# A change to a kernel

A Trainium2 kernel in raw Bass for eight cores. Each change is traced through the code before it is run; then its result is given, and at the end why.

## The inputs

The reference program's inputs, by name, type and shape, before any split over the cores:

~~~text
L0_attn_tokens: float32 [16, 2048, 1024]
L0_attn_norm_w: float32 [1024]
L0_attn_W_in: float32 [256, 1024]
L0_attn_b_in: float32 [256]
L0_attn_W_out: float32 [1024, 256]
L0_attn_b_out: float32 [1024]
L0_attn_W_skip: float32 [1024, 1024]
L0_attn_b_skip: float32 [1024]
L0_attn_log_decay: float32 [256]
L0_ffn_w1: float32 [4096, 1024]
L0_ffn_conv_w: float32 [4096, 1, 3]
L0_ffn_conv_b: float32 [4096]
L0_ffn_w2: float32 [1024, 4096]
L1_attn_wq: float32 [1024, 1024]
L1_attn_wk: float32 [1024, 1024]
L1_attn_wv: float32 [1024, 1024]
L1_attn_wo: float32 [1024, 1024]
L1_ffn_U1: float32 [1024, 256]
L1_ffn_V1: float32 [256, 4096]
L1_ffn_b1: float32 [4096]
L1_ffn_U2: float32 [4096, 256]
L1_ffn_V2: float32 [256, 1024]
L1_ffn_b2: float32 [1024]
~~~

## The kernel

This version passes the check below. Parts that the changes do not touch are left out, as marked.

~~~python
import contextlib
import numpy as np
import concourse.bass as bass
import concourse.mybir as mybir
from concourse.bass_utils import run_bass_kernel_spmd
F32 = mybir.dt.float32
BF16 = mybir.dt.bfloat16
F16 = mybir.dt.float16
FP8 = mybir.dt.float8e4
I16 = mybir.dt.int16
AF = mybir.ActivationFunctionType
ALU = mybir.AluOpType
AX = mybir.AxisListType
NCORE = 8
B, S, D = 16, 2048, 1024
BPC = B // NCORE
TOK = BPC * S
NT = TOK // 128
# ... lines 19 to 25 stand in the diff
        self.sem, self.n = sem, 0
    def step(self):
        self.n += 1
        return self.sem, 1
    def last(self):
        return self.sem, self.n
class Signals:
    def __init__(self, nc, stk):
        def sem(name):
            return stk.enter_context(nc.semaphore(name))
        def sems(name, n):
            return [sem("%s%d" % (name, i)) for i in range(n)]
        self.own_v, self.own_g = sem("own_v"), sem("own_g")
        self.con_v, self.con_s, self.con_g = sem("con_v"), sem("con_s"), sem("con_g")
        self.ld_const, self.ld_win, self.ld_wout = sem("ld_const"), sem("ld_win"), sem("ld_wout")
        self.ld_wsk = sems("ld_wsk", 2)
        self.ld_low, self.ld_up, self.ld_rank = sem("ld_low"), sem("ld_up"), sem("ld_rank")
        self.ld_conv, self.ld_edge, self.ld_mask = sem("ld_conv"), sem("ld_edge"), sem("ld_mask")
        self.xio = sems("xio", XT)
        self.tile_io = sems("tile_io", 8)
        self.w_load = sems("w_load", 8)
        self.v_out, self.c_out = sems("v_out", 2), sems("c_out", 2)
        self.v_in = sems("v_in", 6)
        self.w_read, self.w_done = sem("w_read"), sem("w_done")
        self.w_acc, self.w_tot, self.w_mean = sem("w_acc"), sem("w_tot"), sem("w_mean")
        self.x_aggr, self.x_small, self.x_norm = sem("x_aggr"), sem("x_small"), sem("x_norm")
        self.x_turn, self.x_take = sem("x_turn"), sem("x_take")
        self.y_mm, self.y_pre, self.y_ln = sem("y_mm"), sem("y_pre"), sem("y_ln")
        self.y_small, self.y_scaled, self.y_done = sem("y_small"), sem("y_scaled"), sem("y_done")
        self.a_up, self.a_u, self.a_scan = sem("a_up"), sem("a_u"), sem("a_scan")
        self.a_sb, self.a_skip = sem("a_sb"), sem("a_skip")
        self.q_mean, self.q_cen, self.q_max = sem("q_mean"), sem("q_cen"), sem("q_max")
        self.q_scale, self.q_z, self.q_int = sem("q_scale"), sem("q_z"), sem("q_int")
        self.q_turn, self.q_take = sem("q_turn"), sem("q_take")
        self.c_up, self.c_mid, self.c_tap = sem("c_up"), sem("c_mid"), sem("c_tap")
        self.c_silu, self.c_edge, self.c_ext = sem("c_silu"), sem("c_edge"), sem("c_ext")
        self.c_fold, self.c_maxT, self.c_qmax = sem("c_fold"), sem("c_maxT"), sem("c_qmax")
        self.c_rep, self.c_s2, self.c_qs = sem("c_rep"), sem("c_s2"), sem("c_qs")
        self.c_u, self.c_r, self.c_int = sem("c_u"), sem("c_r"), sem("c_int")
        self.c_down, self.c_pst, self.c_pv = sem("c_down"), sem("c_pst"), sem("c_pv")
        self.c_tl, self.c_res = sem("c_tl"), sem("c_res")
        self.e_v, self.e_g, self.e_s, self.e_p = sem("e_v"), sem("e_g"), sem("e_s"), sem("e_p")
        self.b_sel, self.b_scl, self.b_pp = sem("b_sel"), sem("b_scl"), sem("b_pp")
        self.b_ev_v, self.b_ev_s, self.b_vev = sem("b_ev_v"), sem("b_ev_s"), sem("b_vev")
        self.b_S, self.b_nb, self.b_exp = sem("b_S"), sem("b_nb"), sem("b_exp")
        self.b_flip, self.b_prA, self.b_prV = sem("b_flip"), sem("b_prA"), sem("b_prV")
        self.b_av, self.b_cx = sem("b_av"), sem("b_cx")
        self.o_max, self.o_ss, self.o_small = sem("o_max"), sem("o_ss"), sem("o_small")
        self.o_z, self.o_int, self.o_turn = sem("o_z"), sem("o_int"), sem("o_turn")
        self.o_take, self.o_mm, self.o_cl = sem("o_take"), sem("o_mm"), sem("o_cl")
        self.o_pm, self.o_tl, self.o_x3 = sem("o_pm"), sem("o_tl"), sem("o_x3")
        self.f_p, self.f_pT, self.f_h = sem("f_p"), sem("f_pT"), sem("f_h")
        self.f_hs, self.f_q, self.f_qv, self.f_qs = sem("f_hs"), sem("f_q"), sem("f_qv"), sem("f_qs")
class Dram:
    def __init__(self, nc):
        def ext(name, shape):
            return nc.dram_tensor(name, shape, F32, kind="ExternalInput").ap()
        self.x = ext("x", [TOK, 1024])
        self.y = nc.dram_tensor("y", [TOK, 1024], F32, kind="ExternalOutput").ap()
        self.x1 = nc.dram_tensor("x1", [TOK, 1024], F32, kind="Internal").ap()
        self.x2 = nc.dram_tensor("x2", [TOK, 1024], F32, kind="Internal").ap()
# ... lines 87 to 109 left out
class Memory:
# ... lines 111 to 121 left out
    def common(self, stk):
        def sb(name, shape, dt):
            return stk.enter_context(self.nc.sbuf_tensor(name, shape, dt))
        self.ident = sb("ident", [128, 128], BF16)
        self.identf = sb("identf", [128, 128], F32)
        self.idh = sb("idh", [128, 128], F16)
        self.ones = sb("ones", [128, 128], F32)
        self.cmagic = sb("cmagic", [128, 1], F32)
        self.expo = sb("expo", [128, 2, 4], F32)
        self.w1 = sb("c_w1", [128, 8, 4096], FP8)
        self.f_mwc = sb("c_mwc", [128, 2], F32)
        self.f_rs = sb("c_rscale", [128, 2], F32)
        self.f_acc = [sb("c_acc%d" % i, [128, 33], F32) for i in range(2)]
        self.t_mwc = sb("b_mwc", [128, 4], F32)
        self.t_rs = sb("b_rscale", [128, 4], F32)
        self.t_acc = [sb("b_acc%d" % i, [128, 33], F32) for i in range(4)]
        flat = self.w1[:].rearrange("p c f -> p (c f)")
        self.tern = {nm: flat[:, 8192 * i:8192 * (i + 1)].rearrange("p (c e) -> p c e", e=1024)
                     for i, nm in enumerate("oqkv")}
        self.spare = flat[:, 8192:32768]
        self.h2a = sb("c_h2a", [128, 32, 512], BF16)
        self.cxs = [sb("c_xs%d" % i, [128, 1024], F32) for i in range(4)]
        self.cbst = [sb("c_bst%d" % i, [128, 2, 6], F32) for i in range(4)]
        self.cmv = [sb("c_mv%d" % i, [128, 4, 2], F32) for i in range(2)]
        self.csm = [sb("c_sm%d" % i, [128, 8, 4], F32) for i in range(2)]
        self.cw = sb("c_cw", [128, 3, 32], F32)
        self.cb = sb("c_cb", [128, 32], F32)
        area = self.h2a[:].rearrange("p c t -> p (c t)").bitcast(F32)
        self.bxs = [area[:, 4096 * i:4096 * (i + 1)].rearrange("p (s d) -> p s d", s=4)
                    for i in range(2)]
        self.bbst = sb("b_bst", [128, 4, 2, 6], F32)
        self.bmv = [sb("b_mv%d" % i, [128, 4, 2], F32) for i in range(2)]
        self.bsm = [sb("b_sm%d" % i, [128, 12, 4], F32) for i in range(2)]
        self.cqk = sb("b_cqk", [128, 1], F32)
        self.ocs = [self.bxs[i // 4][:, i % 4, :] for i in range(8)]
        self.osm = [sb("o_sm%d" % i, [128, 9, 4], F32) for i in range(3)]
        self.scl0 = sb("b_scl0", [128, 2, 64], F32)
        self.edge = sb("c_edge", [128, 32, 16], BF16)
        self.qeT = sb("c_qeT", [128, 8, 48], BF16)
        area = self.qeT[:].rearrange("p c t -> p (c t)").bitcast(F32)
        self.sel = area[:, 0:128].rearrange("p (h a) -> p h a", a=8)
        self.og = area[:, 128:144]
        area = self.edge[:].rearrange("p c e -> p (c e)")
        self.ogs = area[:, 0:128].bitcast(F32).rearrange("p (s g) -> p s g", g=16)
        self.msk = area[0:8, 256:512].rearrange("p (n h a) -> p n h a", n=2, a=8)
    def scan(self, stk):
        def sb(name, shape, dt):
            return stk.enter_context(self.nc.sbuf_tensor(name, shape, dt))
        def ps(name, shape, dt):
            return stk.enter_context(self.nc.psum_tensor(name, shape, dt))
        self.win = sb("a_win", [128, 8, 256], BF16)
        self.wsk = sb("a_wsk", [128, 8, 1024], BF16)
        self.wout = sb("a_wout", [128, 2, 1024], BF16)
        self.normw = sb("a_normw", [128, 8], F32)
        self.b_in = sb("a_bin", [128, 2], F32)
        self.decay = sb("a_decay", [128, 2, 512], F32)
        self.dec_c = sb("a_decc", [128, 4], F32)
        self.b3 = sb("a_b3", [96, 1024], BF16)
        self.ones3 = sb("a_ones3", [96, 128], BF16)
        self.st_in = sb("a_stin", [128, 8, 256], F32)
        self.st_sk = self.w1[:].rearrange("p c f -> p (c f)").bitcast(F32).rearrange(
            "p (c e) -> p c e", e=1024)
        more = [sb("a_wst%d" % i, [128, 1024], F32) for i in range(2)]
        self.a_scr = [sb("a_scr%d" % i, [128, 1024], BF16)[:] for i in range(2)]
# ... lines 186 to 192 stand in the diff
                     for i in range(2)]
        scan = area[:, 8192:16384].bitcast(F32).rearrange("p (n i t) -> p n i t", n=4, i=2)
        self.us = [scan[:, i] for i in range(2)]
        self.ss = [scan[:, 2 + i] for i in range(2)]
        self.sbf = [sb("a_sbf%d" % i, [128, 2, 512], BF16) for i in range(2)]
        self.tt = [sb("a_tt%d" % i, [128, 1024], F32) for i in range(3)]
        self.abst = [sb("a_bst%d" % i, [128, 2, 6], F32) for i in range(4)]
        self.apv = [sb("a_pv%d" % i, [128, 8], F32) for i in range(12)]
        self.apo = [sb("a_po%d" % i, [128, 5], F32) for i in range(3)]
        self.psU = [ps("a_psU%d" % i, [128, 512], F32) for i in range(2)]
        self.apsT = [ps("a_psT%d" % i, [128, 8, 128], BF16) for i in range(2)]
        self.psY = [ps("a_psY%d" % i, [128, 1024], F32) for i in range(2)]
    def ffn(self, stk):
        def sb(name, shape, dt):
            return stk.enter_context(self.nc.sbuf_tensor(name, shape, dt))
        def ps(name, shape, dt):
            return stk.enter_context(self.nc.psum_tensor(name, shape, dt))
        self.w2 = sb("c_w2", [128, 32, 1024], FP8)
        self.czt = sb("c_zt", [128, 1024], F16)
        self.cxq = sb("c_xq", [128, 1024], BF16)
        cxqT0 = sb("c_xqT0", [128, 8, 512], BF16)
        self.cv = [sb("c_cv%d" % i, [128, 512], F32) for i in range(4)]
        self.mxb = sb("c_mxb", [128, 2, 512], BF16)
        self.mnb = sb("c_mnb", [128, 2, 512], BF16)
        self.cxqT = [cxqT0, sb("c_xqT1", [128, 8, 512], BF16)]
        self.h2 = [self.h2a, sb("c_h2b", [128, 32, 512], BF16)]
        self.uf = [sb("c_uf%d" % i, [128, 4, 128], F32) for i in range(4)]
        ur = sb("c_ur", [128, 2, 4, 128], F16)
        self.ur = [ur[:, i] for i in range(2)]
        self.s2rep = sb("c_s2rep", [128, 512], F32)
        self.cxr = [sb("c_xr%d" % i, [128, 1024], F32) for i in range(2)]
        self.ctl = sb("c_tl", [128, 1024], F32)
        self.qs = [sb("c_qs%d" % i, [128, 5, 4], F32) for i in range(3)]
        self.cpv = [sb("c_pv%d" % i, [128, 6], F32) for i in range(2)]
        self.ste = sb("c_ste", [48, 2, 6], F32)
        self.ve = sb("c_ve", [48, 9], F32)
        self.psH = [ps("c_psH%d" % i, [128, 512], F32) for i in range(2)]
        self.psX = ps("c_psX", [128, 8, 128], BF16)
        self.psR = ps("c_psR", [128, 512], F32)
        self.psO = [ps("c_psO%d" % i, [128, 1024], F32) for i in range(2)]
        spare = self.h2[1][:].rearrange("p c t -> p (c t)")
        self.w2_ring = [spare.bitcast(F32)[:, 1024 * i:1024 * (i + 1)] for i in range(8)]
        self.w2_scr = [ur[:].rearrange("p n c t -> p (n c t)").bitcast(BF16), self.s2rep[:].bitcast(BF16)]
        self.xe = self.cxr[1][0:48]
        self.ze = self.uf[0][0:48].rearrange("p c t -> p (c t)").bitcast(F16)
        self.qe = self.uf[1][0:48].rearrange("p c t -> p (c t)").bitcast(BF16)
        self.he = self.uf[2][:].rearrange("p c t -> p (c t)")[:, 0:384].rearrange(
            "p (c e k) -> p c e k", c=8, k=3)
        self.hs = [self.uf[3][:].rearrange("p c t -> p (c t)")[:, 128 * i:128 * (i + 1)].rearrange(
            "p (c e) -> p c e", c=8) for i in range(2)]
        self.t_ring = [b[:] for b in self.cxs] + [
            self.cxqT[b][:].rearrange("p c t -> p (c t)").bitcast(F32)[:, 1024 * n:1024 * (n + 1)]
            for b in range(2) for n in range(2)]
        self.t_scr = [self.czt[:].bitcast(BF16), self.cxq[:]]
    def attention(self, stk):
        def sb(name, shape, dt):
            return stk.enter_context(self.nc.sbuf_tensor(name, shape, dt))
        def ps(name, shape, dt):
            return stk.enter_context(self.nc.psum_tensor(name, shape, dt))
        qg0 = sb("b_qg0", [72, 4, 16, 128], BF16)
        kg0 = sb("b_kg0", [72, 4, 16, 128], BF16)
# ... lines 254 to 281 left out
    def tail(self, stk):
        def sb(name, shape, dt):
            return stk.enter_context(self.nc.sbuf_tensor(name, shape, dt))
# ... lines 285 to 292 left out
        self.fxs = self.cxs + [sb("f_xs%d" % i, [128, 1024], F32) for i in range(4, XT)]
# ... lines 294 to 313 left out
def x_loaded(n):
    return 32 * (n // XR) + 16
def x_stored(n):
    return 32 * (n // XR) + 32
def fx_base(slot):
    return 32 * len(range(slot, NT, XR)) if slot < XR else 0
# ... lines 320 to 359 left out
               s.reads + len(s.steps), s.rounds)
    return a, c, s, r
W_SCAN, W_FFN, W_SUM, W_RND = streams()
def load_piece(E, m, s, p, ring, src, j, first=()):
    _, w, n = p.steps[j]
    old = j - p.slots
    if old < 0:
        for sem, value in first:
            E.wait_ge(sem, value)
    elif p.steps[old][0] == "sum":
        E.wait_ge(s.w_read, p.read(old))
    else:
        E.wait_ge(s.w_done, p.round_no[old])
    E.dma_start(out=ring[j % p.slots], in_=src[w][n]).then_inc(s.w_load[j % p.slots], 16)
def read_piece(E, m, s, p, ring, scr, acc, rs, mean, j):
    kind, w, n = p.steps[j]
    st = ring[j % p.slots]
    E.wait_ge(s.w_load[j % p.slots], p.loaded(j))
    if kind == "sum":
        E.activation(scr[j % 2], st, AF.Abs, accum_out=acc[w][:, n:n + 1])._wait_ge(
            s.w_read, max(p.read(j - 2), 0)).then_inc(s.w_read, 1)
    else:
        E.activation(integers(st), st, AF.Identity, scale=rs[:, w:w + 1])._wait_ge(
            s.w_mean, mean[w]).then_inc(s.w_read, 1)
def integers(st):
    return st.bitcast(I16)[:, 0:1024]
def settle_piece(E, m, s, p, ring, dst, j):
    kind, w, n = p.steps[j]
    if kind != "round":
        return
    E.tensor_scalar(dst(w, n), integers(ring[j % p.slots]), 1.0, -1.0, ALU.min, ALU.max, saturate=False)._wait_ge(
        s.w_read, p.read(j)).then_inc(s.w_done, 1)
def mean_sums(E, s, p, acc, n, no, w):
    E.reduce_sum(acc[:, 32:33], acc[:, 0:n], axis=AX.X)._wait_ge(
        s.w_read, p.last_read(w)).then_inc(s.w_acc, 1)
def mean_total(E, m, s, out, acc, no):
    E.wait_ge(s.w_acc, no)
    E.matmul(out[:, 0:1], m.ones[:], acc[:, 32:33], start=True, stop=True).then_inc(s.w_tot, 1)
def mean_close(E, s, own, total, mwc, rs, n, no):
    E.tensor_scalar(mwc, total[:, 0:1], 1.0 / (131072 * n), 1e-5, ALU.mult, ALU.max)._wait_ge(
        s.w_tot, no).then_inc(*own.step())
    E.reciprocal(rs, mwc)._wait_ge(*own.last()).then_inc(s.w_mean, 1)
F_MEAN = (1, 2)
T_MEAN = (3, 4, 5, 6)
CQK = 7
def scan_steps(n):
    return [c for c in range(5 * n // 2, 5 * (n + 1) // 2) if c < len(W_SCAN.steps) + W_SCAN.lag]
def scan_sync(E, m, s, d):
    x_t, src = tiles(d.x), w_sources(d)
    wsk_r = d.w_skip_t.rearrange("(c p) e -> p c e", p=128)
    ring_first = {0: [(s.con_g, 2)], 1: [(s.con_g, 2)], 2: [(s.con_v, 3)], 3: [(s.con_v, 3)]}
    def fetch(n):
        if n >= XR:
            E.wait_ge(s.xio[n % XR], x_stored(n - XR))
        E.dma_start(out=m.axs[n % XR][:], in_=x_t[n]).then_inc(s.xio[n % XR], 16)
    for n in range(4):
        fetch(n)
    E.dma_start(out=m.st_in[:], in_=d.w_in_t.rearrange("(c p) n -> p c n", p=128)).then_inc(
        s.ld_win, 16)
    for j in range(2):
        E.dma_start(out=m.st_sk[:, 4 * j:4 * j + 4, :], in_=wsk_r[:, 4 * j:4 * j + 4, :]).then_inc(
# ... lines 421 to 437 stand in the diff
                for j in range(W_SCAN.slots):
                    load_piece(E, m, s, W_SCAN, m.a_ring, src, j, ring_first.get(j, ()))
            j = c - W_SCAN.lag + W_SCAN.slots
            if W_SCAN.slots <= j < len(W_SCAN.steps):
                load_piece(E, m, s, W_SCAN, m.a_ring, src, j)
def w_sources(d):
    return [[d.w1_t[128 * (n // 4):128 * (n // 4 + 1), 1024 * (n % 4):1024 * (n % 4 + 1)]
             for n in range(32)],
            [d.w2_t[128 * n:128 * (n + 1), :] for n in range(32)]]
def scan_scalar(E, m, s, d):
    y_t = tiles(d.x1)
    for dst, src in ((m.normw[:], d.norm_w[:]), (m.b_in[:], d.b_in[:]),
                     (m.tt[0][0:1, :], d.b_out[:]), (m.tt[1][0:1, :], d.b_skip[:]),
                     (m.dec_c[:, 0:2], d.log_decay[:])):
        E.dma_start(out=dst, in_=src).then_inc(s.ld_const, 16)
    E.activation(m.dec_c[:, 2:4], m.dec_c[:, 0:2], AF.Sigmoid)._wait_ge(s.ld_const, 80).then_inc(
        s.con_s, 1)
    def norm(n):
        v = m.apv[n % 12]
        if n >= 2:
            E.wait_ge(s.x_turn, n - 1)
        E.activation(m.axr[n % 2][:], m.axs[n % XR][:], AF.Identity, bias=v[:, 6:7],
                     scale=v[:, 4:5])._wait_ge(s.x_small, n + 1).then_inc(s.x_norm, 1)
    def project(k):
        for i in range(2):
            E.activation(m.us[k % 2][:, i, :], m.psU[i][:], AF.Identity,
                         bias=m.b_in[:, i:i + 1])._wait_ge(s.a_up, 2 * k + i + 1).then_inc(s.a_u, 1)
    def states(k):
        if k >= 2:
            E.wait_ge(s.y_mm, 4 * (k - 2) + 4)
        for i in range(2):
            E.copy(m.sbf[k % 2][:, i, :], m.ss[k % 2][:, i, :])._wait_ge(
                s.a_scan, 2 * k + i + 1).then_inc(s.a_sb, 1)
    def rescale(n):
        o, y = m.apo[n % 3], m.tt[n % 3]
        E.activation(y[:], y[:], AF.Identity, bias=o[:, 4:5], scale=o[:, 3:4])._wait_ge(
            s.y_small, n + 1).then_inc(s.y_scaled, 1)
    def put(n):
        E.wait_ge(s.y_done, n + 1)
        E.dma_start(out=y_t[n], in_=m.axs[n % XR][:]).then_inc(s.xio[n % XR], 16)
    for n in range(4):
        norm(n)
    project(0)
    for c in range(1, 8, 2):
        ins = E.activation(m.wsk[:, c, :], m.st_sk[:, c, :], AF.Identity,
                           scale=m.normw[:, c:c + 1])._wait_ge(s.ld_wsk[c // 4], 16)
        if c == 7:
            ins.then_inc(s.con_s, 1)
    states(0)
# ... lines 487 to 492 stand in the diff
            if c < len(W_SCAN.steps):
# ... lines 494 to 501 stand in the diff
            states(n // 4 + 1)
def scan_vector(E, m, s, own):
    for buf, value in ((m.ones, 1.0), (m.cmagic, MAGIC)):
        E.memset(buf[:], value)
    E.memset(m.expo[:, 0], -0.5)
    E.memset(m.expo[:, 1], -1.0)
    E.memset(m.identf[:], 1.0).then_inc(s.con_v, 1)
    E.tensor_copy(m.idh[:], m.identf[:])._wait_ge(s.con_g, 1)
    E.tensor_copy(m.ident[:], m.identf[:]).then_inc(s.con_v, 1)
    E.memset(m.ones3[:], 1.0)
    E.memset(m.b3[:], 0.0).then_inc(*own.step())
    cleared = own.last()
    def stats(n):
        bs, v, x = m.abst[n % 2], m.apv[n % 12], m.axs[n % XR]
        if n >= 2:
            E.wait_ge(s.x_aggr, n - 1)
        E.bn_stats(bs[:, 0, :], x[:, 0:512])._wait_ge(s.xio[n % XR], x_loaded(n))
        E.bn_stats(bs[:, 1, :], x[:, 512:1024]).then_inc(*own.step())
        E.bn_aggr(v[:, 0:2], bs[:])._wait_ge(*own.last()).then_inc(s.x_aggr, 1)
    def take(n):
        k, t = n // 4, n % 4
        if k >= 2:
            E.wait_ge(s.a_skip, 4 * (k - 2) + 4)
        E.tensor_copy(m.axrT[k % 2][:, :, 128 * t:128 * (t + 1)], m.apsT[n % 2][:])._wait_ge(
            s.x_turn, n + 1).then_inc(s.x_take, 1)
    def project(k):
        for i in range(2):
            init = 0.0 if k % 4 == 0 else m.ss[(k - 1) % 2][:, i, 511:512]
            if k >= 2:
                E.wait_ge(s.a_sb, 2 * (k - 2) + i + 1)
            if k:
                E.wait_ge(s.a_scan, 2 * (k - 1) + i + 1)
            else:
                E.wait_ge(s.con_g, 3)
            E.tensor_tensor_scan(m.ss[k % 2][:, i, :], m.decay[:, i, :], m.us[k % 2][:, i, :], init,
                                 ALU.mult, ALU.add)._wait_ge(s.a_u, 2 * k + i + 1).then_inc(s.a_scan, 1)
    def join(n):
        v, o, x, y, bs = m.apv[n % 12], m.apo[n % 3], m.axs[n % XR], m.tt[n % 3], m.abst[2 + n % 2]
        if n >= 3:
            E.wait_ge(s.y_done, n - 2)
        E.wait_ge(s.y_mm, n + 1)
        E.scalar_tensor_tensor(y[:, 0:512], x[:, 0:512], v[:, 5:6], m.psY[n % 2][:, 0:512],
                               ALU.mult, ALU.add)
        E.scalar_tensor_tensor(y[:, 512:1024], x[:, 512:1024], v[:, 5:6], m.psY[n % 2][:, 512:1024],
                               ALU.mult, ALU.add).then_inc(s.y_pre, 1)
        E.bn_stats(bs[:, 0, :], y[:, 0:512])._wait_ge(s.y_pre, n + 1)
        E.bn_stats(bs[:, 1, :], y[:, 512:1024]).then_inc(*own.step())
        E.bn_aggr(o[:, 0:2], bs[:])._wait_ge(*own.last()).then_inc(s.y_ln, 1)
    def biases():
        total, rest = m.tt[0][0:1, :], m.tt[2][0:1, :]
        E.wait_ge(*cleared)
        E.tensor_tensor(total, total, m.tt[1][0:1, :], ALU.add)._wait_ge(
            s.ld_const, 80).then_inc(*own.step())
        for row in (0, 32, 64):
            ins = E.tensor_copy(m.b3[row:row + 1, :], total)._wait_ge(*own.last())
            if row < 64:
                ins.then_inc(*own.step())
                E.tensor_copy(rest, m.b3[row:row + 1, :])._wait_ge(*own.last()).then_inc(*own.step())
                E.tensor_tensor(total, total, rest, ALU.subtract)._wait_ge(
                    *own.last()).then_inc(*own.step())
    for n in range(4):
        stats(n)
    for n in range(4):
        take(n)
    biases()
    for c in range(0, 8, 2):
        E.tensor_scalar(m.wsk[:, c, :], m.st_sk[:, c, :], m.normw[:, c:c + 1], None,
                        ALU.mult)._wait_ge(s.ld_wsk[c // 4], 16)
    for i in range(2):
        ins = E.tensor_copy(m.wout[:, i, :], m.st_out[:, i, :])._wait_ge(s.ld_wout, 16)
        if i == 1:
            ins.then_inc(s.con_v, 1)
# ... lines 574 to 586 stand in the diff
            join(n)
        if n + 1 < NT and n % 4 == 3:
            project(n // 4 + 1)
        for c in scan_steps(n):
            if c >= W_SCAN.lag:
                settle_piece(E, m, s, W_SCAN, m.a_ring, w1_piece(m), c - W_SCAN.lag)
        if n >= 29:
            for i in range(2 * n - 58, 2 * n - 56):
                measure_vector(E, m, s, own, i, 0)
def w1_piece(m):
    return lambda w, n: m.w1[:, n // 4, 1024 * (n % 4):1024 * (n % 4 + 1)]
def scan_tensor(E, m, s):
    def turn(n):
        if n >= 2:
            E.wait_ge(s.x_take, n - 1)
        E.wait_ge(s.x_norm, n + 1)
        for c in range(8):
            ins = E.transpose(m.apsT[n % 2][:, c, :], m.axr[n % 2][:, 128 * c:128 * (c + 1)], m.ident[:])
        ins.then_inc(s.x_turn, 1)
    def project(k):
        E.wait_ge(s.x_take, 4 * k + 4)
        for i in range(2):
            if k:
                E.wait_ge(s.a_u, 2 * (k - 1) + i + 1)
            for c in range(8):
                ins = E.matmul(m.psU[i][:], m.win[:, c, 128 * i:128 * (i + 1)], m.axrT[k % 2][:, c, :],
                               start=(c == 0), stop=(c == 7))
            ins.then_inc(s.a_up, 1)
    def skip(n):
        k, t = n // 4, n % 4
        if n >= 2:
            E.wait_ge(s.y_pre, n - 1)
        for half in range(2):
            cols = slice(512 * half, 512 * (half + 1))
            E.matmul(m.psY[n % 2][:, cols], m.ones3[:], m.b3[:, cols], start=True, stop=False)
            E.wait_ge(s.x_take, 4 * k + 4)
            for c in range(8):
                ins = E.matmul(m.psY[n % 2][:, cols], m.axrT[k % 2][:, c, 128 * t:128 * (t + 1)],
                               m.wsk[:, c, cols], start=False, stop=False)
        ins.then_inc(s.a_skip, 1)
    def outer(n):
        k, t = n // 4, n % 4
        for half in range(2):
            cols = slice(512 * half, 512 * (half + 1))
            for i in range(2):
                E.wait_ge(s.a_sb, 2 * k + i + 1)
                ins = E.matmul(m.psY[n % 2][:, cols], m.sbf[k % 2][:, i, 128 * t:128 * (t + 1)],
                               m.wout[:, i, cols], start=False, stop=(i == 1))
        ins.then_inc(s.y_mm, 1)
    E.wait_ge(s.con_v, 2)
    for n in range(4):
        turn(n)
    E.wait_ge(s.con_g, 2)
    project(0)
    E.wait_ge(s.con_v, 3)
    E.wait_ge(s.con_s, 2)
    skip(0)
    turn(4)
    for n in range(NT + 4):
        if n == 14:
            E.wait_ge(s.a_u, 7)
            mean_total(E, m, s, m.psU[0], m.f_acc[0], 1)
        if n + 5 < NT:
            turn(n + 5)
        if n < NT:
            outer(n)
        if n + 1 < NT:
            skip(n + 1)
        if n + 2 < NT and n % 4 == 2:
            if n == 14:
                E.wait_ge(s.w_mean, 1)
            project(n // 4 + 1)
def scan_gpsimd(E, m, s, own):
    E.affine_select(m.identf[:], m.identf[:], [[-1, 128]], ALU.is_equal, 0.0, base=0,
                    channel_multiplier=1)._wait_ge(s.con_v, 1).then_inc(s.con_g, 1)
    E.memset(m.decay[:], 1.0)
    def small(n):
        v = m.apv[n % 12]
        E.tensor_scalar(v[:, 2:3], v[:, 1:2], 1.0 + 1e-4, 1e-9, ALU.mult, ALU.add)._wait_ge(
            s.x_aggr, n + 1)
        E.tensor_scalar(v[:, 3:4], v[:, 1:2], 1e-5, None, ALU.add).then_inc(*own.step())
        E.tensor_tensor(v[:, 4:6], v[:, 2:4], m.expo[:, 0, 0:2], ALU.pow)._wait_ge(
            *own.last()).then_inc(*own.step())
        E.tensor_scalar(v[:, 6:7], v[:, 0:1], -1.0, v[:, 4:5], ALU.mult, ALU.mult)._wait_ge(
            *own.last()).then_inc(s.x_small, 1)
    def finish(n):
        o = m.apo[n % 3]
        E.tensor_scalar(o[:, 2:3], o[:, 1:2], 1e-5, None, ALU.add)._wait_ge(
            s.y_ln, n + 1).then_inc(*own.step())
        E.tensor_tensor(o[:, 3:4], o[:, 2:3], m.expo[:, 0, 0:1], ALU.pow)._wait_ge(
            *own.last()).then_inc(*own.step())
        E.tensor_scalar(o[:, 4:5], o[:, 0:1], -1.0, o[:, 3:4], ALU.mult, ALU.mult)._wait_ge(
            *own.last()).then_inc(s.y_small, 1)
    def leave(n):
        x, y = m.axs[n % XR], m.tt[n % 3]
        E.tensor_tensor(x[:], y[:], x[:], ALU.add)._wait_ge(s.y_scaled, n + 1).then_inc(s.y_done, 1)
    for n in range(4):
        small(n)
    E.wait_ge(s.ld_const, 80)
    for c in range(8):
        if c == 0:
            E.wait_ge(s.ld_win, 16)
        ins = E.tensor_scalar(m.win[:, c, :], m.st_in[:, c, :], m.normw[:, c:c + 1], 1.0, ALU.mult,
                              ALU.mult)
    ins.then_inc(s.con_g, 1)
    E.wait_ge(s.con_s, 1)
    for i in range(2):
# ... lines 694 to 704 stand in the diff
            finish(n)
        if n >= 29:
            for i in range(2 * n - 58, 2 * n - 56):
                measure_gpsimd(E, m, s, own, i, 0)
def measure_vector(E, m, s, own, i, k):
    mv, sm = m.cmv[k % 2], m.csm[k % 2]
    if i in (0, 2, 4, 6):
        t = i // 2
        n = 4 * k + t
        x, bs = m.cxs[n % 4], m.cbst[n % 2]
        if n >= 2:
            E.wait_ge(s.q_mean, n - 1)
        E.bn_stats(bs[:, 0, :], x[:, 0:512])._wait_ge(s.tile_io[n % 4], 16 * k + 16)
        E.bn_stats(bs[:, 1, :], x[:, 512:1024]).then_inc(*own.step())
        if k >= 2:
            E.wait_ge(s.q_scale, k - 1)
        E.bn_aggr(mv[:, t, :], bs[:])._wait_ge(*own.last()).then_inc(s.q_mean, 1)
    if i in (3, 5, 7, 9):
        t = (i - 3) // 2
        n = 4 * k + t
        E.reduce_max(sm[:, 0, t:t + 1], m.cxs[n % 4][:], axis=AX.X,
                     apply_absolute_value=True)._wait_ge(s.q_cen, n + 1).then_inc(s.q_max, 1)
def measure_gpsimd(E, m, s, own, i, k):
    mv, sm = m.cmv[k % 2], m.csm[k % 2]
    if i in (1, 3, 5, 7):
        t = i // 2
        n = 4 * k + t
        x = m.cxs[n % 4]
        E.tensor_scalar(x[:], x[:], -1.0, mv[:, t, 0:1], ALU.mult, ALU.add)._wait_ge(
            s.q_mean, n + 1).then_inc(s.q_cen, 1)
    if i == 11:
        am, ve, rs, a, a7, rc, iv, _ = (sm[:, j, :] for j in range(8))
        if k >= 2:
            E.wait_ge(s.q_int, 4 * (k - 2) + 4)
        E.tensor_scalar(ve, mv[:, :, 1], 1e-5, None, ALU.add)._wait_ge(
            s.q_max, 4 * k + 4).then_inc(*own.step())
        E.tensor_tensor(rs, ve, m.expo[:, 0, :], ALU.pow)._wait_ge(*own.last()).then_inc(*own.step())
        E.tensor_tensor(a, am, rs, ALU.mult)._wait_ge(*own.last()).then_inc(*own.step())
        E.tensor_scalar(a7, a, 1e-5, 1.0 / 127.0, ALU.max, ALU.mult)._wait_ge(
            *own.last()).then_inc(*own.step())
        E.tensor_tensor(rc, a7, m.expo[:, 1, :], ALU.pow)._wait_ge(*own.last()).then_inc(*own.step())
        E.tensor_tensor(iv, rc, rs, ALU.mult)._wait_ge(*own.last()).then_inc(*own.step())
        E.tensor_scalar(iv, iv, -1.0, None, ALU.mult)._wait_ge(*own.last()).then_inc(s.q_scale, 1)
SLOTS = [(k, i) for k in range(NW + 2) for i in range(32)]
ROUNDING = {}
for _n in range(32):
    ROUNDING.setdefault(4 + _n // 2 if _n < 8 else _n, []).append(_n)
EDGE_AT = {}
for _c in range(0, 32, 4):
    EDGE_AT.setdefault(max(_c + 1, 4 * (_c // 8) + 16), []).append(_c)
EXT_AT = {_g + 17: (_g,) for _g in range(15)}
def rounded(k, i):
    return [32 * (k - 1) + n for n in ROUNDING.get(i, ())] if 0 <= k - 1 < NW else []
def before(k, i):
    return (k, i - 1) if i else (k - 1, 31)
def ended(k, i, d):
    g = 32 * k + i - d - 47
    return g // 8 if g >= 0 and g % 8 == 0 and g // 8 < NT else None
def down_piece(k, i):
    g = 32 * (k - 1) + i - 8
    return g if 0 <= g < 32 * NW else None
def w2_places(k, i):
    if k or i == 13 or i > 29:
        return []
    first = 2 * i - (0 if i < 13 else 2)
    return [first, first + 1]
def sum_places(k, i):
    if k != NW - 1 or i < 4:
        return []
    first = (i - 4) + len([j for j in range(4, i) if j % 6 == 0])
    return [first, first + 1] if i % 6 == 0 else [first]
def round_place(k, i):
    c = 32 * (k - NW) + i - 3
    return c if 0 <= c <= 32 else None
def quant_times(i, first):
    return (i - first) // 3 if i in (first, first + 3, first + 6, first + 9) else None
def edge_rows(w):
    t0 = 512 * w
    lo = t0 if w % 4 == 0 else t0 - 1
    hi = t0 + 512 if w % 4 == 3 else t0 + 513
    return t0, lo, hi, 6 * w + (1 if w % 4 == 0 else 0)
def t_sources(d):
    return [[d.wq[nm][128 * c:128 * (c + 1), :] for c in range(8)] for nm in "qkvo"]
def ffn_sync(E, m, s, d):
    x_t, y_t = tiles(d.x1), tiles(d.x2)
    w_src, t_src = w_sources(d), t_sources(d)
    def fetch(n):
        E.wait_ge(s.q_z, n - 3)
        E.dma_start(out=m.cxs[n % 4][:], in_=x_t[n]).then_inc(s.tile_io[n % 4], 16)
    def fetch_residual(n):
        if n >= 2:
            E.wait_ge(s.tile_io[4 + n % 2], r_stored(n - 2))
# ... lines 797 to 808 stand in the diff
    E.wait_ge(s.e_v, 1)
    for w in range(NW):
        t0, lo, hi, r0 = edge_rows(w)
        E.dma_start(out=m.xe[r0:6 * w + 3, :], in_=d.x1[lo:t0 + 2, :]).then_inc(s.ld_edge, 16)
        E.dma_start(out=m.xe[6 * w + 3:6 * w + 3 + hi - t0 - 510, :],
                    in_=d.x1[t0 + 510:hi, :]).then_inc(s.ld_edge, 16)
    fetch_residual(0)
    for k, i in SLOTS:
        for c in w2_places(k, i):
            if c + 6 < len(W_FFN.steps):
                if c < 2:
                    E.wait_ge(s.y_mm, NT)
                load_piece(E, m, s, W_FFN, m.w2_ring, w_src, c + 6)
        t = ended(k, i, 3)
        if t is not None:
            E.wait_ge(s.c_res, t + 1)
            E.dma_start(out=y_t[t], in_=m.cxr[t % 2][:]).then_inc(s.tile_io[4 + t % 2], 16)
            if t + 2 < NT:
                fetch_residual(t + 2)
        if (k, i) == (NW - 1, 0):
            for j in range(6):
                first = [(s.q_z, NT - 3 + j)] if j < 4 else [(s.c_up, 32 * (NW - 1))]
                load_piece(E, m, s, W_SUM, m.t_ring, t_src, j, first)
        for c in sum_places(k, i):
            if c and c + 5 < 32:
                load_piece(E, m, s, W_SUM, m.t_ring, t_src, c + 5)
        if (k, i) == (NW, 0):
            for j in range(8):
                first = ([(s.w_read, W_SUM.read((30, 31, 26, 27, 28, 29)[j]))] if j < 6
                         else [(s.c_up, 32 * NW)])
                load_piece(E, m, s, W_RND, m.t_ring, t_src, j, first)
        c = round_place(k, i)
        if c and c + 7 < 32:
            load_piece(E, m, s, W_RND, m.t_ring, t_src, c + 7)
        if k + 1 < NW and quant_times(i, 13) is not None:
            n = 4 * (k + 1) + quant_times(i, 13)
            if n + 4 < NT:
                fetch(n + 4)
        if (k, i) == (NW, 8):
            E.wait_ge(s.c_down, 32 * (NW - 2) + 32)
            for b in range(2):
                E.wait_ge(s.tile_io[4 + b], r_stored(6 + b))
            for b in range(2):
                attn_fetch(E, m, s, d, b)
        if (k, i) == (0, 24):
            fetch_residual(1)
def attn_fetch(E, m, s, d, k):
    x_t = d.x2.rearrange("(k s p) d -> k p s d", p=128, s=4)
    if k >= 2:
        E.wait_ge(s.q_z, NT + 4 * (k - 2) + 4)
    E.dma_start(out=m.bxs[k % 2], in_=x_t[k]).then_inc(s.tile_io[6 + k % 2], 16)
def ffn_scalar(E, m, s):
    def quantise(n):
        E.wait_ge(s.q_scale, n // 4 + 1)
        if n:
            E.wait_ge(s.q_int, n)
        E.activation(m.czt[:], m.cxs[n % 4][:], AF.Identity, bias=m.cmagic[:],
                     scale=m.csm[n // 4 % 2][:, 6, n % 4:n % 4 + 1]).then_inc(s.q_z, 1)
    E.wait_ge(s.ld_conv, 32)
    for n in range(4):
        quantise(n)
    for k, i in SLOTS:
# ... lines 871 to 881 left out
        for c in w2_places(k, i):
            read_piece(E, m, s, W_FFN, m.w2_ring, m.w2_scr, m.f_acc, m.f_rs, F_MEAN, c)
# ... lines 884 to 923 left out
def ffn_vector(E, m, s, own):
# ... lines 925 to 1009 left out
    for k, i in SLOTS:
# ... lines 1011 to 1014 left out
        if (k, i) == (0, 13):
            mean_sums(E, s, W_FFN, m.f_acc[1], 32, 2, 1)
# ... lines 1017 to 1026 left out
        for c in w2_places(k, i):
            if c == 26:
                E.wait_ge(s.y_mm, NT)
            settle_piece(E, m, s, W_FFN, m.w2_ring, lambda w, n: m.w2[:, n, :], c)
# ... lines 1031 to 1450 left out
    E.dma_start(out=m.ocs[n % 8], in_=tiles(d.ctx)[n]).then_inc(s.tile_io[n % 8], 16)
# ... lines 1452 to 1713 left out
def tail_sync(E, m, s, d):
    x_t, y_t = tiles(d.x2), tiles(d.y)
    def fetch_x(n):
        if n >= XT:
            E.wait_ge(s.xio[n % XT], fx_stored(n - XT))
        E.dma_start(out=m.fxs[n % XT][:], in_=x_t[n]).then_inc(s.xio[n % XT], 16)
# ... lines 1720 to 1723 left out
    E.dma_start(out=m.b1[:], in_=d.b1[:]).then_inc(s.ld_const, 16)
    E.dma_start(out=m.b2rep[:], in_=d.b2[:].broadcast_to([128, 1024])).then_inc(s.ld_const, 16)
    for g in TSLOTS:
        n = due(g, OUT + 5)
        if n is not None:
            E.wait_ge(s.y_done, NT + n + 1)
            E.dma_start(out=y_t[n], in_=m.fxs[n % XT][:]).then_inc(s.xio[n % XT], 16)
# ... lines 1731 to 1737 left out
    for n in range(NT - XT, NT):
        E.wait_ge(s.xio[n % XT], fx_stored(n))
def tail_scalar(E, m, s):
# ... lines 1741 to 1750 left out
        E.activation(m.otl, target(m, n), AF.Identity, bias=v[:, 4:5], scale=v[:, 3:4])._wait_ge(
            s.o_pm, n + 1).then_inc(s.o_tl, 1)
    def norm(n):
        v = m.fpv[n % 2]
        if n >= 2:
            E.wait_ge(s.x_turn, NT + n - 1)
        E.activation(m.fxn[n % 2][:], m.fxs[n % XT][:], AF.Identity, bias=v[:, 4:5],
                     scale=v[:, 3:4])._wait_ge(s.x_small, NT + n + 1).then_inc(s.x_norm, 1)
# ... lines 1759 to 1773 left out
    for g in TSLOTS:
# ... lines 1775 to 1785 left out
        if n is not None:
            norm(n)
# ... lines 1788 to 1798 left out
def tail_vector(E, m, s, own):
# ... lines 1800 to 1817 left out
    def stats(n):
        bs, v, x = m.fbst[n % 2], m.fpv[n % 2], m.fxs[n % XT]
        if n >= 2:
            E.wait_ge(s.x_norm, NT + n - 1)
        E.bn_stats(bs[:, 0, :], x[:, 0:512])._wait_ge(s.o_x3, n + 1)
        E.bn_stats(bs[:, 1, :], x[:, 512:1024]).then_inc(*own.step())
        E.bn_aggr(v[:, 0:2], bs[:])._wait_ge(*own.last()).then_inc(s.x_aggr, 1)
# ... lines 1825 to 1854 left out
    for g in TSLOTS:
# ... lines 1856 to 1865 left out
        if n is not None:
            stats(n)
# ... lines 1868 to 1985 left out
def tail_gpsimd(E, m, s, d, own):
# ... lines 1987 to 1998 left out
    def residual(n):
        x = m.fxs[n % XT]
        E.wait_ge(s.xio[n % XT], fx_loaded(n))
        E.tensor_tensor(x[:], m.otl, x[:], ALU.add)._wait_ge(s.o_tl, n + 1).then_inc(s.o_x3, 1)
    def small(n):
        v = m.fpv[n % 2]
        E.tensor_scalar(v[:, 2:3], v[:, 1:2], 1e-5, None, ALU.add)._wait_ge(
            s.x_aggr, NT + n + 1).then_inc(*own.step())
        E.tensor_tensor(v[:, 3:4], v[:, 2:3], m.expo[:, 0, 0:1], ALU.pow)._wait_ge(
            *own.last()).then_inc(*own.step())
        E.tensor_scalar(v[:, 4:5], v[:, 0:1], -1.0, v[:, 3:4], ALU.mult, ALU.mult)._wait_ge(
            *own.last()).then_inc(s.x_small, 1)
# ... lines 2011 to 2023 left out
    E.dma_start(out=m.u1[:], in_=d.u1.rearrange("(c p) n -> p c n", p=128)).then_inc(s.ld_low, 16)
    for j in range(2):
        E.dma_start(out=m.v1[:, :, 2048 * j:2048 * (j + 1)],
                    in_=v1_r[:, :, 2048 * j:2048 * (j + 1)]).then_inc(s.ld_up, 16)
        E.dma_start(out=m.u2[:, 16 * j:16 * (j + 1), :],
                    in_=u2_r[:, 16 * j:16 * (j + 1), :]).then_inc(s.ld_rank, 16)
    E.dma_start(out=m.v2[:], in_=d.v2.rearrange("(c p) f -> p c f", p=128)).then_inc(s.ld_rank, 16)
    for g in TSLOTS:
# ... lines 2032 to 2038 left out
        if n is not None:
            small(n)
# ... lines 2041 to 2061 left out
    own = Own(s.own_v)
# ... lines 2063 to 2072 left out
    own = Own(s.own_g)
# ... lines 2074 to 2152 left out
~~~

## The check

Each version is built for the chip and then run in the instruction-level simulator with its race detector on. The run must end, and the outputs must be finite and agree with the reference within bounds. A version can fail by a data race, a semaphore race, a deadlock, NaN or inf, wrong values, a read of memory that it has not written, or a refusal by the build. The simulator fills memory that was never written with NaN and refuses most reads of bytes that still belong to an earlier tile.

## Change 1, to the kernel above

~~~diff
--- before.py
+++ after.py
@@ -19,7 +19,7 @@
 NW = TOK // 512
 MAGIC = 1536.0
 BIG = 1.0e30
-XR = 12
+XR = 14
 XT = 14
 class Own:
     def __init__(self, sem):
@@ -186,7 +186,8 @@
         self.st_out = sb("a_stout", [128, 2, 1024], F32)
         self.a_ring = [buf[:].rearrange("p c f -> p (c f)")[:, 1024 * i:1024 * (i + 1)]
                        for buf in (self.st_in, self.st_out) for i in range(2)] + [b[:] for b in more]
-        self.axs = [sb("a_xs%d" % i, [128, 1024], F32) for i in range(8)] + self.cxs
+        own = [sb("a_xs%d" % i, [128, 1024], F32) for i in range(10)]
+        self.axs = own[6:10] + self.cxs + own[0:6]
         self.axr = [sb("a_xr%d" % i, [128, 1024], BF16) for i in range(2)]
         area = self.h2a[:].rearrange("p c t -> p (c t)")
         self.axrT = [area[:, 4096 * i:4096 * (i + 1)].rearrange("p (c t) -> p c t", c=8)
@@ -421,17 +422,17 @@
             s.ld_wsk[j], 16)
     E.dma_start(out=m.st_out[:], in_=d.w_out_t.rearrange("(c p) e -> p c e", p=128)).then_inc(
         s.ld_wout, 16)
-    for n in range(4, 12):
+    for n in range(4, 13):
         fetch(n)
     E.dma_start(out=m.cw[:], in_=d.conv_w[:]).then_inc(s.ld_conv, 16)
     E.dma_start(out=m.cb[:], in_=d.conv_b[:]).then_inc(s.ld_conv, 16)
     for n in range(NT + 4):
-        if n >= 4 and n + 8 < NT:
-            fetch(n + 8)
+        if n >= 4 and n + 9 < NT:
+            fetch(n + 9)
         if n == 28:
             for i in range(4):
                 E.wait_ge(s.xio[i], x_stored(i))
-                E.wait_ge(s.xio[8 + i], x_stored(20 + i))
+                E.wait_ge(s.xio[4 + i], x_stored(18 + i))
                 E.dma_start(out=m.cxs[i][:], in_=tiles(d.x1)[i]).then_inc(s.tile_io[i], 16)
         for c in scan_steps(n):
             if c == 0:
@@ -487,6 +488,8 @@
     norm(4)
     norm(5)
     for n in range(NT + 4):
+        if n + 6 < NT:
+            norm(n + 6)
         if n + 1 < NT and n % 4 == 3:
             project(n // 4 + 1)
         for c in scan_steps(n):
@@ -494,8 +497,6 @@
                 read_piece(E, m, s, W_SCAN, m.a_ring, m.a_scr, m.f_acc, m.f_rs, F_MEAN, c)
         if 1 <= n <= NT:
             rescale(n - 1)
-        if n + 6 < NT:
-            norm(n + 6)
         if 3 <= n < NT + 3:
             put(n - 3)
         if n + 1 < NT and n % 4 == 3:
@@ -574,13 +575,14 @@
     stats(4)
     project(0)
     stats(5)
+    stats(6)
     take(4)
     for n in range(NT + 4):
         if n == 14:
             mean_sums(E, s, W_SCAN, m.f_acc[0], 32, 1, 0)
             mean_close(E, s, own, m.psU[0], m.f_mwc[:, 0:1], m.f_rs[:, 0:1], 32, 1)
-        if n + 6 < NT:
-            stats(n + 6)
+        if n + 7 < NT:
+            stats(n + 7)
         if n + 5 < NT:
             take(n + 5)
         if n < NT:
@@ -694,11 +696,11 @@
         ins = E.tensor_scalar(m.decay[:, i, :], m.decay[:, i, :], m.dec_c[:, 2 + i:3 + i], 1.0, ALU.mult,
                               ALU.mult)
     ins.then_inc(s.con_g, 1)
-    for n in range(4, 6):
+    for n in range(4, 7):
         small(n)
     for n in range(NT + 4):
-        if n + 6 < NT:
-            small(n + 6)
+        if n + 7 < NT:
+            small(n + 7)
         if 2 <= n < NT + 2:
             leave(n - 2)
         if n < NT:
@@ -797,12 +799,10 @@
         elif n:
             E.wait_ge(s.e_p, 1)
         E.dma_start(out=m.cxr[n % 2][:], in_=x_t[n]).then_inc(s.tile_io[4 + n % 2], 16)
-    for n in range(24, NT):
+    for n in range(22, NT):
         E.wait_ge(s.xio[n % XR], x_stored(n))
-        if n >= 26:
-            load_piece(E, m, s, W_FFN, m.w2_ring, w_src, n - 26)
-    for n in range(20, 24):
-        E.wait_ge(s.xio[n % XR], x_stored(n))
+        if 24 <= n < 30:
+            load_piece(E, m, s, W_FFN, m.w2_ring, w_src, n - 24)
     E.wait_ge(s.y_done, NT)
     for n in range(4):
         fetch(n + 4)
~~~

### Trace

1. The hunks in order.
   - `XR` goes from 12 to 14. It enters `x_loaded`, `x_stored`, `fx_base` and every `axs[n % XR]`.
   - `axs` becomes `own[6:10] + self.cxs + own[0:6]`, adding two [128,1024] F32 buffers. `cxs` moves from slots 8-11 to slots 4-7.
   - Sync prefetches tiles 4..12, then `fetch(n + 9)`. At n = 28 it waits on `xio[4 + i]`.
   - Scalar `norm(n + 6)` moves ahead of `project`, `read_piece` and `rescale`.
   - Vector runs `stats(6)` before its loop and `stats(n + 7)` inside it.
   - GpSimd runs `small(6)` before its loop and `small(n + 7)` inside it.
   - `ffn_sync` waits for stores 22..31 and loads W_FFN pieces 0..5 at n = 24..29.

2. Space: scan grows by 8192 bytes per partition.
   - Scan sum: win 4096, wsk 16384, wout 4096, decay 4096, b3 2048, ones3 256, st_in 8192, wst 8192, scr 4096, st_out 8192, own 40960, axr 4096, sbf 4096, tt 12288, small tensors 692. Total: 121780.
   - FFN sum: w2 32768, czt and cxq 4096, cxqT 16384, cv 8192, mxb and mnb 4096, h2b 32768, uf 8192, ur 2048, s2rep 2048, cxr 8192, ctl 4096, small tensors 372. Total: 123252.
   - Both phases stand on the same `common`. `common` is 88736, so scan reaches 210516 against 211988 for FFN.
   - Rounding the small scan tensors to 32 bytes adds about 140. FFN already fits, so scan fits.

3. Slots: 4 + 4 + 6 = 14 entries, and `xio` has `XT` = 14 semaphores.
   - Tile 13 is fetched at n = 4 into unused slot 13.
   - Tile 14 is fetched at n = 5 and waits for `xio[0]` >= 32.
   - Tile 28 is fetched at n = 19 and waits for `x_stored(14)` = 64. Tile 31 is fetched at n = 22.
   - Slots 0-3 end at 96, the others at 64. `fx_base` gives `32 * len(range(slot, NT, 14))`, which is 96 for slots 0-3 and 64 for 4-13. The tail base agrees.

4. Does the n = 28 block reuse `cxs` safely? `cxs[i]` is now `axs[4 + i]`. Its last tile is 18 + i, and `x_stored(18 + i)` = 64, the final value. `x_stored(i)` = 32 covers the x1 rows being read. No later tile uses slots 4-7. Closed.

5. Can the fetches stall the loop? `fetch(n + 9)` waits for store n - 5, which scalar issues in iteration n - 2. `stats(n + 7)` at vector iteration n needs the fetch of sync iteration n - 2, hence store n - 7 from scalar iteration n - 4. Ring loads in earlier sync iterations wait on reads and settles of those iterations. No cycle appears.

6. Can the earlier `norm(n + 6)` block something it needs?
   - It waits for `x_turn` >= n + 5, that is `turn(n + 4)`, the early part of PE iteration n - 1. Before that PE needs `skip(n - 1)`, hence `join(n - 3)`, hence `leave(n - 6)`, whose rescale is in scalar iteration n - 5.
   - It also needs `small(n + 6)` from GpSimd iteration n - 1. Iteration n - 2 there holds `leave(n - 4)`, whose rescale is scalar iteration n - 3, and `finish(n - 2)`, which needs `join(n - 2)`. That join needs `y_done` for tile n - 5.
   - None needs scalar iteration n. At n = 0, `norm(6)` needs `turn(4)` and `small(6)`; `turn(4)` needs `norm(4)`, issued before the loop.

7. The mean point: vector iteration 14 runs `mean_sums` before `stats(21)`. `norm(21)` at scalar iteration 15 needs `small(21)` (GpSimd iteration 14). `mean_sums` waits on the w1 sum reads; by the step count 5n/2, c = 31 falls in scalar iteration 12. `mean_total` waits for `a_u` 7, from scalar iteration 11. If c = 32 in scalar iteration 13 waits for `w_mean`, the new order has already issued `norm(19)`, and PE iteration 13 needs only `norm(18)`. Closed.

8. `apv[n % 12]`: `stats(n)` runs in vector iteration n - 7, after `join(n - 12)`, which followed `norm(n - 12)` through `y_mm`. Start: `stats(6)` stands after `project(0)`, which needs `con_g` 3. GpSimd raises that before `small(4)`, so there is no cycle.

9. Address overlay of the FFN ring on scan memory, offsets from the end of `common`. `own[j]` starts at 59744 + 4096j; `w2_ring[j]` starts at 65536 + 4096j. So ring j overlaps own j+1 and own j+2. Last tiles: own0..5 hold 22..27, own6..9 hold 28..31. Ring 0 needs tiles 23 and 24, and loads after the wait on 24. Ring 4 needs 27 and 28 at n = 28. Ring 5 needs 28 and 29 at n = 29. Rings 6 and 7 need up to 31, and load after the whole wait loop. Every load closes on its own store wait.

10. `w_load` sharing: could an FFN load meet a scan wait? W_FFN has 58 steps by `w2_places`, with rounds from 26, so scan appears to carry 70 steps. Scalar then reads c = 67..69 in iteration 27, before `put(24)` in that same iteration. The wait on store 24 therefore follows those waits. Closed under that count; `streams` itself is left out.

11. Other overlays shift, since axr, sbf and tt move up 8192. `ur` and `s2rep` now cover sbf1 and tt0. Scalar writes them after its last `put(31)` waited for `y_done` 32, which implies every outer product and leave. `cxr[0]` and the edge loads come after sync's `E.wait_ge(s.y_done, NT)`. `uf` covers own9, axr and sbf. The printed edge loads follow the store wait on 31; its writers are left out.

12. `cxr[1]`, which is also `xe`, starts at 114688 and now covers parts of tt1 and tt2. Formerly scan ended near 113728, below it. Sync waits `e_v` 1 before loading edges, so something on Vector may prepare `xe` before that. If it writes `xe` without a wait, it could meet `leave(31)` on tt1, because Vector's last printed wait, `q_cen` 4, follows only `leave(30)`. The `ffn_vector` lines are left out, so this stays open and is no printed fault.

13. Every printed wait, slot and overlay agrees with the new depth. The riskiest new access in print is the early ring load over the `own` buffers, closed by `E.wait_ge(s.xio[n % XR], x_stored(n))` with pieces at n - 24. The unseen preparation of `xe` is the remaining risk, and would show as a data race. The forecast is that the version passes.

Verdict before the run: it passes the check (chance of passing: 62 in 100).

### Result

The version passed the check. It also gave the right result on a Trainium2 chip.

## Why change 1 passed

A near version failed with a data race:

~~~text
RaceCondition: Single-core race (core 0)
WRITE(c_h2b) without proper synchronization with prior op READ(a_xs1) which is DVE instruction #348, but this WRITE is only synchronized with DVE instructions through #345. The current op is SDMA packets on HWDGE queue of SP (qSPDynamicHW) engines 0,1,2,3,4,5,6,7,8,9,10,11,12,13,14,15 (#112 on engine 0).
[cut]
~~~

From that version to this one:

~~~diff
--- before.py
+++ after.py
@@ -188,5 +188,5 @@
                        for buf in (self.st_in, self.st_out) for i in range(2)] + [b[:] for b in more]
         own = [sb("a_xs%d" % i, [128, 1024], F32) for i in range(10)]
-        self.axs = own[0:4] + self.cxs + own[4:10]
+        self.axs = own[6:10] + self.cxs + own[0:6]
         self.axr = [sb("a_xr%d" % i, [128, 1024], BF16) for i in range(2)]
         area = self.h2a[:].rearrange("p c t -> p (c t)")
@@ -800,10 +800,8 @@
             E.wait_ge(s.e_p, 1)
         E.dma_start(out=m.cxr[n % 2][:], in_=x_t[n]).then_inc(s.tile_io[4 + n % 2], 16)
-    for n in range(24, NT):
+    for n in range(22, NT):
         E.wait_ge(s.xio[n % XR], x_stored(n))
-        if n >= 26:
-            load_piece(E, m, s, W_FFN, m.w2_ring, w_src, n - 26)
-    for n in range(18, 24):
-        E.wait_ge(s.xio[n % XR], x_stored(n))
+        if 24 <= n < 30:
+            load_piece(E, m, s, W_FFN, m.w2_ring, w_src, n - 24)
     E.wait_ge(s.y_done, NT)
     for n in range(4):
~~~

The easiest place to break is the early FFN weight load in `ffn_sync`. `w2_ring` lies in `c_h2b`, whose bytes in the scan phase belong to the `own` buffers. Counted from the end of `common`, `own[j]` starts at 59744 + 4096j and ring j at 65536 + 4096j, so ring j covers parts of own j+1 and own j+2.

With `self.axs = own[6:10] + self.cxs + own[0:6]`, own 0..5 last hold tiles 22..27 and own 6..9 hold tiles 28..31. Ring j therefore needs tiles 23+j and 24+j finished. Piece `n - 24` is loaded after `E.wait_ge(s.xio[n % XR], x_stored(n))` has passed tiles 22 to n, which covers both for rings 0 to 5. Rings 6 and 7 load after the whole wait loop.

The near version had `own[0:4]` first, so own1, which is `a_xs1`, last held tile 29. It loaded ring 0 at n = 26, after waits on tiles 24 to 26 only. The message reports that unordered pair: a write to `c_h2b` against a DVE read of `a_xs1`, ordered only through #345 while the read is #348. Ring 0 is the only ring over own1, so the write is its load; the wait on store 26 already follows the reads of own1's earlier tiles and `stats(29)`, which Vector issued in iteration 22, so the read is `join(29)`. The rule, from the code and the message, is that a load must be ordered after the last compute instructions that use the bytes it covers.

The trace in hindsight. Step 9 decided it, with step 13 naming the same line: the overlap and last-tile table matches the wait before each ring load, and the near version's message confirms that `c_h2b` lies over `a_xs1`. 

Step 10 rested on a count of 70 scan steps inferred from `w2_places`, because `streams` is left out. Steps 11 and 12 left the unprinted FFN writers of `uf` and `xe` open. The simulator pass shows no race reported for these; it does not by itself settle the chip, where the printed result is one right run.

To carry over. When buffer slots are reordered or a ring deepened under memory that a later phase reuses, recompute which tile last occupies each byte range and check that every early load waits for that tile, not merely for a tile with a nearby number.
